# A change to a kernel

A Trainium2 kernel in raw Bass for eight cores. Each change is traced through the code before it is run; then its result is given, and at the end why.

## The inputs

From the reference program:

~~~python
kernel_name = 'mk_macaron_d1_jaxref_r8_6ba0c9'
~~~

The reference program's inputs, by name, type and shape, before any split over the cores:

~~~text
L0_attn_x: float32 [8, 512, 128]
L0_attn_w_qkv: float32 [384, 128]
L0_attn_w_out: float32 [128, 128]
L0_ffn_cn_w1: float32 [128, 128]
L0_ffn_cn_b1: float32 [128]
L0_ffn_cn_w2: float32 [128, 64]
L0_ffn_cn_b2: float32 [64]
L0_ffn_cn_w3: float32 [64, 32]
L0_ffn_cn_b3: float32 [32]
L0_ffn_cn_w4: float32 [32, 1]
L0_ffn_cn_b4: float32 [1]
L0_ffn_gc_w1: float32 [128, 64]
L0_ffn_gc_b1: float32 [64]
L0_ffn_gc_w2: float32 [64, 32]
L0_ffn_gc_b2: float32 [32]
L0_ffn_gc_w3: float32 [32, 1]
L0_ffn_gc_b3: float32 [1]
L0_ffn_adaptive_range: float32 [1]
~~~

## The kernel

This version passes the check below. Parts that the changes do not touch are left out, as marked.

~~~python
from contextlib import ExitStack
import concourse.bass as bass
from concourse import mybir
P = 128
F32 = mybir.dt.float32
BF16 = mybir.dt.bfloat16
ALU = mybir.AluOpType
ACT = mybir.ActivationFunctionType
AX_X = mybir.AxisListType.X
S, D, H = 512, 128, 16
DH = D // H
T = S // P
HALF_T = T // 2
HS = S // 2
PAIRS = H // 2
CYCLES = 3
EPS = 1e-5
BASE_COUPLING = 0.1
GF_SHARE, TF_SHARE = 0.7, 0.3
SCALE = float(DH) ** -0.5
Q_PARTS = [0, 0, 0, 1, 2, 1]
K_PARTS = [2, 1, 0, 0, 0, 1]
TERMS = len(Q_PARTS)
HC = 64
MAX_COL = TERMS * DH
QUARTER = 4
QUARTERS = H // QUARTER
VC = 32
GROUP = P // VC
GROUPS = H // GROUP
SLOTS = 8
LEAD = 3
SCORES_TIME = 46, 25
MAX_AT = (4, 13)
WARM = 12, 4, (2, 3, 2, 11), 1, 1
PV_LAG = 2
PV_AT = 1
PV_TAKE = 2
SUMS_AT = [(H - 3, 2), (H - 2, 0), (H - 2, 3)]
FILL_AT = (3, 7, 11, 15)
RING = 3
def scores_behind(n):
    span, count = SCORES_TIME
    return [j + 2 * LEAD for j in range(2 * (H - LEAD)) if j * span // count == n]
def ring_order():
    exps = []
    for first in range(0, H, GROUP):
        one, two = (range(first, first + 2), range(first + 2, first + 4))
        exps += [("exp", h, mt) for mt in range(T - 1) for h in one]
        exps += [("exp", h, mt) for mt in range(T - 1) for h in two]
        exps += [("exp", h, T - 1) for h in range(first, first + 4)]
    order = [("k", 1), ("q", 1), ("max", 0)]
    for n, item in enumerate(exps):
        if n % (T * GROUP) in MAX_AT and n // 8 + 1 < PAIRS:
            order.append(("max", n // 8 + 1))
        order.append(item)
        if n in FILL_AT:
            at = FILL_AT.index(n)
            order.append(("kq"[at % 2], 2 + at // 2))
    return order, {item: n for n, item in enumerate(order)}, {item: n for n, item in enumerate(exps)}
def slots(parts, part):
    at = [i for i, v in enumerate(parts) if v == part]
    return slice(at[0], at[-1] + 1, at[1] - at[0] if len(at) > 1 else 1)
SMALL = [("ident", 128), ("w1", 128), ("w1t", 128), ("w2", 64), ("w3", 64), ("w4", 2), ("g1", 64), ("g2", 32),
         ("g3", 128), ("sign", 128), ("b1row", 128), ("b1", 1), ("b2", 1), ("b3", 1), ("gb1", 1), ("gb2", 1), ("gb3", 1),
         ("ar", 1), ("rowsign", 1)]
LARGE = [("wqk0", 128), ("wqk1", 128), ("wv", 128), ("wo", D), ("cos", T * DH // 2), ("sin", T * DH // 2),
         ("minus_sin", T * DH // 2)]
def columns(fields):
    at, where = 0, {}
    for name, width in fields:
        where[name] = slice(at, at + width)
        at += width
    return where, at
def macaron_kernel(nc, x, small, large, out):
    with ExitStack() as ctx:
        def sb(name, shape, dt=F32):
            return ctx.enter_context(nc.sbuf_tensor(name, shape, dt))
        ps = ctx.enter_context(nc.psum_tensor("ps", [P, 8, 512], F32))
        CHAIN, ZU, GLOBAL, WARM_BANK = (0, 1), (2, 3), 4, 7
        QK_BANKS, V_BANK = (5, 6), 7
        TURN_BANKS = ((1, 7), (0, 6))
        RING_BANKS, PV_BANK, SCORE_BANK = (0, 7, 1), 6, 2
        DEN_BANKS, ON_BANKS, Y_BANKS = (4, 5), (2, 3), (0, 1)
        ring, ring_at, exp_at = ring_order()
        sw, n_small = columns(SMALL)
        lw, n_large = columns(LARGE)
        smalls, larges = sb("smalls", [P, n_small]), sb("larges", [P, n_large])
        def w(name, rows=P):
            return smalls[0:rows, sw[name]]
        def lg(name):
            return larges[:, lw[name]]
        xs = [sb(f"x{i}", [P, T, D]) for i in range(4)]
        xn = sb("xn", [P, T, D])
        tx, tw1, tw2 = sb("tx", [P, T, D]), sb("tw1", [P, T, D]), sb("tw2", [P, T, D])
        out1, out2, acc = sb("out1", [P, T, D]), sb("out2", [P, T, D]), sb("acc", [P, T, D])
        stats, mv = sb("stats", [P, T, 6]), sb("mv", [P, T, 2])
        var, rstd, minus_half = sb("var", [P, T]), sb("rstd", [P, T]), sb("minus_half", [P, T])
        xT = sb("xT", [P, 2, HS])
        z = [sb(f"z{i}", [P, T, D]) for i in range(3)]
        u1, zb = sb("u1", [P, T, D]), sb("zb", [P, T, D])
        h1, h2, h3 = sb("h1", [P, 2, HS]), sb("h2", [P, 2, P]), sb("h3", [65, 2, P])
        th, cc, nc0 = sb("th", [P, 2, 2]), sb("cc", [P, 3, 2, 2]), sb("nc0", [P, 2, 2])
        gm, gh1, gh2, gth, s0 = sb("gm", [P, 2]), sb("gh1", [64, 1]), sb("gh2", [32, 1]), sb("gth", [P, 1]), sb("s0", [P, HALF_T])
        gb3h, ar_tf, ar_gf = sb("gb3h", [P, 1]), sb("ar_tf", [P, 1]), sb("ar_gf", [P, 1])
        w1both = sb("w1both", [P, 2, D])
        half_sign = sb("half_sign", [P, D])
        ident_bf = sb("ident_bf", [P, P], BF16)
        table_probe = sb("table_probe", [P, 2])
        qk1 = sb("qk1", [P, S])
# ... lines 111 to 115 left out
        kst = sb("kst", [P, PAIRS, 2, S], BF16)
# ... lines 117 to 125 left out
        def s(name):
            if name not in sems:
                sems[name] = ctx.enter_context(nc.semaphore(name))
            return sems[name]
        for name in ("x_in0 x_in1 small_in large_in half_ready warm_ready weights_ready kst_zero vst_ready tok_ready "
                     "ident_ready gh1_ready gh1_done gh2_ready gh2_done gth_ready gth_done s0_done "
                     "qk_ready0 qk_ready1 qk1_done v_ready v_done s_ready s_used m_hi m_parts ring_ready "
                     "ring_used k_turned q_turned k_even k_odd k_filled1 k_filled2 k_filled3 q_filled pv_ready pv_used den_ready rden_done on_done onT_ready onT_done proj_ready y2_done "
# ... lines 134 to 137 left out
                for name in ("rope_mul", "rope_sum", "part0", "rest", "part1", "part2"):
                    s(f"{name}_{half}{e}")
        for a in range(2):
            for name in ("ln_stats ln_mv ln_var ln_rstd xn_done xT_ready xT_done L1_ready h1_done L2_ready h2_done L3_ready "
                         "h3_done L4_ready th_done zu_ready zb_done z0_done c_done z_done nc_done u_done out1_done out2_done state_mul "
                         "tx_done tw1_done tw2_done acc_done y_done").split():
                s(f"{name}{a}")
        x_dram = x.rearrange("(t p) d -> p t d", p=P)
        out_dram = out.rearrange("(t p) d -> p t d", p=P)
        tiles = lambda a: slice(HALF_T * a, HALF_T * a + HALF_T)
        block = ctx.enter_context(nc.Block())
        def by_head(half, e):
            return tok[:, half, e, :, 0:MAX_COL].rearrange("p h (s d) -> p h s d", d=DH)
        def dims(v):
            return v.rearrange("p (h d) -> p h d", d=DH)
        def part_slots(half, e, part):
            return by_head(half, e)[:, :, slots((Q_PARTS, K_PARTS)[e], part), :]
        def one_slot(half, e, part):
            return by_head(half, e)[:, :, (Q_PARTS, K_PARTS)[e].index(part), :]
        def turned(bank):
            return ps[:, bank, :].bitcast(BF16).rearrange("p (r c) -> p r c", r=2)
# ... lines 159 to 171 left out
        def subtract_first(engine, queue, half, e):
            queue.wait_ge(s(f"part0_{half}{e}"), 1)
            engine.tensor_tensor(dims(rest[:, half, e]), dims(rope[:, half, e]), one_slot(half, e, 0), ALU.subtract)\
                .then_inc(s(f"rest_{half}{e}"), 1)
        def subtract_second(engine, queue, half, e):
            queue.wait_ge(s(f"part1_{half}{e}"), 1)
            if half == 0 and e == 1:
                queue.wait_ge(s("tok_ready"), 2)
            engine.tensor_tensor(one_slot(half, e, 2), dims(rest[:, half, e]), one_slot(half, e, 1), ALU.subtract)\
                .then_inc(s(f"part2_{half}{e}"), 1)
        def qk_columns(v, e):
            return v.rearrange("p (t e c) -> p t e c", t=T, e=2)[:, :, e]
        @block.sync
        def _(sp):
            sp.dma_start(xs[0][:, tiles(0)], x_dram[:, tiles(0)]).then_inc(s("x_in0"), 16)
            sp.dma_start(smalls[:], small).then_inc(s("small_in"), 16)
            sp.dma_start(larges[:], large).then_inc(s("large_in"), 16)
            sp.wait_ge(s("kst_zero"), 2)
            for quarter in range(1, QUARTERS):
                sp.wait_ge(s("ring_used"), ring_at["k", quarter] + 1)
                for par in range(2):
                    rows, pairs = slice(64 * par, 64 * par + 64), slice(2 * quarter, 2 * quarter + 2)
                    sp.dma_start(kst[rows, pairs, par, :], kboth[rows, quarter % 2]).then_inc(s(f"k_filled{quarter}"), 16)
            for a in range(2):
                sp.wait_ge(s(f"y_done{a}"), 2 * HALF_T)
                sp.dma_start(out_dram[:, tiles(a)], xs[3][:, tiles(a)]).then_inc(s("out_done"), 16)
            sp.wait_ge(s("out_done"), 32)
        @block.gpsimd
        def _(pool):
            nc.gpsimd.memset(minus_half[:], -0.5).then_inc(s("half_ready"), 1)
            nc.gpsimd.memset(warm[:].bitcast(F32), 0.0).then_inc(s("warm_ready"), 1)
            def invert(call, a):
                pool.wait_ge(s(f"ln_var{a}"), call + 1)
                nc.gpsimd.tensor_tensor(rstd[:, tiles(a)], var[:, tiles(a)], minus_half[:, tiles(a)], ALU.pow)\
                    .then_inc(s(f"ln_rstd{a}"), 1)
            def twist(dst, src, a, done, signs):
                for c in range(2):
                    to, of = slice(64 * c, 64 * c + 64), slice(64 - 64 * c, 128 - 64 * c)
                    sign = signs[:, to].unsqueeze(1).to_broadcast([P, HALF_T, 64])
                    last = nc.gpsimd.tensor_tensor(dst[:, tiles(a), to], src[:, tiles(a), of], sign, ALU.mult)
                last.then_inc(s(f"{done}{a}"), 1)
            def state(n, c, a, after, turned_state, before, done):
                pool.wait_ge(s(f"c_done{a}"), CYCLES * n + c + 1)
                pool.wait_ge(s(f"{('tx_done', 'tw1_done')[c]}{a}"), n + 1)
                factor = cc[:, c, a].unsqueeze(2).to_broadcast([P, HALF_T, D])
                nc.gpsimd.tensor_tensor(after[:, tiles(a)], turned_state[:, tiles(a)], factor, ALU.mult)\
                    .then_inc(s(f"state_mul{a}"), 1)
                pool.wait_ge(s(f"state_mul{a}"), 2 * n + c + 1)
                nc.gpsimd.tensor_tensor(after[:, tiles(a)], after[:, tiles(a)], before[:, tiles(a)], ALU.add)\
                    .then_inc(s(f"{done}{a}"), 1)
            def attention_constants():
                nc.gpsimd.memset(vst[:].rearrange("p t h c -> p (t h c)"), 0.0).then_inc(s("vst_ready"), 1)
                pool.wait_ge(s("vst_ready"), 1)
                nc.gpsimd.memset(vst[:].rearrange("p t h c -> p (t h) c")[:, :, DH:DH + 1], 1.0)\
                    .then_inc(s("vst_ready"), 1)
                by_column = tok[:].rearrange("p f e h c -> p (f e h) c")
                nc.gpsimd.memset(by_column[:, :, MAX_COL:HC], 0.0).then_inc(s("tok_ready"), 1)
                pool.wait_ge(s("tok_ready"), 1)
                for half in range(2):
                    last = nc.gpsimd.memset(tok[:, half, 1, :, MAX_COL:MAX_COL + 2], 1.0)
                last.then_inc(s("tok_ready"), 1)
            def feed_forward(n):
                for a in range(2):
                    pool.wait_ge(s(f"xn_done{a}"), 2 * n + 1)
                    twist(tx, xn, a, "tx_done", w("sign"))
                if n == 0:
                    attention_constants()
                for a in range(2):
                    state(n, 0, a, out1, tx, xn, "out1_done")
                    pool.wait_ge(s(f"out1_done{a}"), n + 1)
                    twist(tw1, out1, a, "tw1_done", w("sign"))
                for a in range(2):
                    state(n, 1, a, out2, tw1, out1, "out2_done")
                    pool.wait_ge(s(f"out2_done{a}"), n + 1)
                    pool.wait_ge(s("ident_ready"), 1)
                    twist(tw2, out2, a, "tw2_done", half_sign[:])
            pool.wait_ge(s("half_ready"), 1)
            for a in range(2):
                invert(0, a)
            pool.wait_ge(s("small_in"), 16)
            feed_forward(0)
            for a in range(2):
                invert(1, a)
            pool.wait_ge(s("large_in"), 16)
            pool.wait_ge(s("qk1_done"), 1)
            for e in (1, 0):
                rotate(nc.gpsimd, pool, 1, e, qk_columns(qk1[:], e))
# ... lines 259 to 266 left out
        def _(dve):
            def token_stats(call, a, src):
                for t in range(HALF_T * a, HALF_T * a + HALF_T):
                    last = nc.vector.bn_stats(stats[:, t], src[:, t])
                last.then_inc(s(f"ln_stats{a}"), 1)
            def aggregate(call, a):
# ... lines 273 to 277 left out
                nc.vector.tensor_scalar(var[:, tiles(a)], mv[:, tiles(a), 1], EPS, None, ALU.add)\
                    .then_inc(s(f"ln_var{a}"), 1)
            def moments(call, a, src):
                token_stats(call, a, src)
                aggregate(call, a)
            def normalise(call, a, src):
                dve.wait_ge(s(f"ln_rstd{a}"), call + 1)
                for t in range(HALF_T * a, HALF_T * a + HALF_T):
                    last = nc.vector.tensor_scalar(xn[:, t], src[:, t], mv[:, t, 0:1], rstd[:, t:t + 1],
                                                   ALU.subtract, ALU.mult)
                last.then_inc(s(f"xn_done{a}"), 1)
            def first_layer(a):
                return ps[:, ZU[a], :].rearrange("p (t e d) -> p t e d", t=HALF_T, e=2)
            def take_z(n, a):
                dve.wait_ge(s(f"zu_ready{a}"), HALF_T * (n + 1))
                nc.vector.tensor_tensor(zb[:, tiles(a)], first_layer(a)[:, :, 0],
                                        w("b1row").unsqueeze(1).to_broadcast([P, HALF_T, D]), ALU.add)\
                    .then_inc(s(f"zb_done{a}"), 1)
            def coupling(n, c, a):
                it = CYCLES * n + c
                dve.wait_ge(s(f"th_done{a}"), it + 1)
                nc.vector.scalar_tensor_tensor(cc[:, c, a], th[:, a], ar_tf[:], s0[:], ALU.mult, ALU.add)\
                    .then_inc(s(f"c_done{a}"), 1)
                dve.wait_ge(s(f"c_done{a}"), it + 1)
            def next_z(n, c, a):
                if c == 0:
                    dve.wait_ge(s(f"zb_done{a}"), n + 1)
                else:
                    dve.wait_ge(s(f"u_done{a}"), n + 1)
                for k in range(HALF_T):
                    t = HALF_T * a + k
                    u = first_layer(a)[:, k, 1] if c == 0 else u1[:, t]
                    nc.vector.scalar_tensor_tensor(z[c + 1][:, t], u, cc[:, c, a, k:k + 1],
                                                   (zb, z[1])[c][:, t], ALU.mult, ALU.add).then_inc(s(f"z_done{a}"), 1)
            def next_u(n, a):
                nc.vector.tensor_copy(z[0][:, tiles(a)], first_layer(a)[:, :, 0]).then_inc(s(f"z0_done{a}"), 1)
                nc.vector.tensor_scalar(nc0[:, a], cc[:, 0, a], -1.0, None, ALU.mult).then_inc(s(f"nc_done{a}"), 1)
                dve.wait_ge(s(f"nc_done{a}"), n + 1)
                dve.wait_ge(s(f"z0_done{a}"), n + 1)
                for k in range(HALF_T):
                    t = HALF_T * a + k
                    last = nc.vector.scalar_tensor_tensor(u1[:, t], z[0][:, t], nc0[:, a, k:k + 1],
                                                          first_layer(a)[:, k, 1], ALU.mult, ALU.add)
                last.then_inc(s(f"u_done{a}"), 1)
            def add_second(n, a):
                dve.wait_ge(s(f"out2_done{a}"), n + 1)
                half = lambda v: v[:, tiles(a)].rearrange("p t d -> p (t d)")
                nc.vector.scalar_tensor_tensor(half(acc), half(out2), 0.5, half(xs[2 * n]), ALU.mult, ALU.add)\
                    .then_inc(s(f"acc_done{a}"), 1)
            def finish(n, a):
                dve.wait_ge(s(f"tw2_done{a}"), n + 1)
                dve.wait_ge(s(f"acc_done{a}"), n + 1)
                for k in range(HALF_T):
                    t = HALF_T * a + k
                    nc.vector.scalar_tensor_tensor(xs[2 * n + 1][:, t], tw2[:, t], cc[:, 2, a, k:k + 1], acc[:, t],
                                                   ALU.mult, ALU.add).then_inc(s(f"y_done{a}"), 1)
            def feed_forward(n):
                dve.wait_ge(s("gth_done"), n + 1)
                nc.vector.tensor_scalar(s0[:], gth[:].to_broadcast([P, HALF_T]), ar_gf[:], BASE_COUPLING, ALU.mult, ALU.add)\
                    .then_inc(s("s0_done"), 1)
                take_z(n, 0)
                dve.wait_ge(s("s0_done"), n + 1)
                coupling(n, 0, 0)
                next_z(n, 0, 0)
                take_z(n, 1)
                coupling(n, 0, 1)
                next_z(n, 0, 1)
                for a in range(2):
                    next_u(n, a)
                for a in range(2):
                    coupling(n, 1, a)
                    next_z(n, 1, a)
                for a in range(2):
                    add_second(n, a)
                for a in range(2):
                    coupling(n, 2, a)
                    finish(n, a)
                    if n == 0:
                        dve.wait_ge(s(f"y_done{a}"), HALF_T)
                        moments(1, a, xs[1])
            for a in range(2):
                dve.wait_ge(s(f"x_in{a}"), 16)
                moments(0, a, xs[0])
            dve.wait_ge(s("small_in"), 16)
            normalise(0, 0, xs[0])
            nc.vector.tensor_copy(w1both[:, 0], w("w1"))
            nc.vector.tensor_scalar(w1both[:, 1], w("w1t"), w("rowsign"), None, ALU.mult)
            normalise(0, 1, xs[0])
            nc.vector.tensor_scalar(ar_tf[:], w("ar"), TF_SHARE, None, ALU.mult)
            nc.vector.tensor_scalar(ar_gf[:], w("ar"), GF_SHARE, None, ALU.mult)
            nc.vector.memset(h3[64:65].rearrange("p a c -> p (a c)"), 1.0)
            nc.vector.tensor_scalar(gb3h[:], w("gb3"), 0.5, None, ALU.mult).then_inc(s("weights_ready"), 1)
            nc.vector.tensor_scalar(half_sign[:], w("sign"), 0.5, None, ALU.mult)
            nc.vector.tensor_copy(ident_bf[:], w("ident")).then_inc(s("ident_ready"), 1)
            for par in range(2):
                other = kst[64 - 64 * par:128 - 64 * par, :, par, :]
                nc.vector.memset(other.bitcast(F32), 0.0).then_inc(s("kst_zero"), 1)
            dve.wait_ge(s("weights_ready"), 1)
            feed_forward(0)
            for a in range(2):
                normalise(1, a, xs[1])
            dve.wait_ge(s("large_in"), 16)
            dve.wait_ge(s("qk_ready0"), 1)
            for e in (1, 0):
# ... lines 382 to 439 left out
        @block.scalar
        def _(act):
            act.dma_start(xs[0][:, tiles(1)], x_dram[:, tiles(1)]).then_inc(s("x_in1"), 16)
            def copy(dst, src):
                return nc.scalar.activation(dst, src, ACT.Copy)
            def chain(a, rows, n):
                return ps[0:rows, CHAIN[a], 0:n]
            def take_xT(call, a, sums):
                act.wait_ge(s(f"xT_ready{a}"), call + 1)
                nc.scalar.activation(xT[:, a], chain(a, P, HS), ACT.Copy, accum_out=gm[:, a:a + 1] if sums else None)\
                    .then_inc(s(f"xT_done{a}"), 1)
            def gelu1(it, a):
                act.wait_ge(s(f"L1_ready{a}"), HALF_T * (it + 1))
                bias = {"bias": w("b1")} if it % CYCLES == 0 else {}
                nc.scalar.activation(h1[:, a], chain(a, P, HS), ACT.Gelu, **bias).then_inc(s(f"h1_done{a}"), 1)
            def gelu2(it, a):
                act.wait_ge(s(f"L2_ready{a}"), it + 1)
                nc.scalar.activation(h2[:, a], chain(a, P, P), ACT.Gelu, bias=w("b2")).then_inc(s(f"h2_done{a}"), 1)
            def gelu3(it, a):
                act.wait_ge(s(f"L3_ready{a}"), it + 1)
                nc.scalar.activation(h3[0:64, a], chain(a, 64, P), ACT.Gelu, bias=w("b3", 64)).then_inc(s(f"h3_done{a}"), 1)
            def tanh(it, a):
                act.wait_ge(s(f"L4_ready{a}"), it + 1)
                nc.scalar.activation(th[:, a], chain(a, P, HALF_T), ACT.Tanh, scale=0.5).then_inc(s(f"th_done{a}"), 1)
            def global1(n):
                act.wait_ge(s("gh1_ready"), n + 1)
                nc.scalar.activation(gh1[:], ps[0:64, GLOBAL, 0:1], ACT.Gelu, bias=w("gb1", 64), scale=1.0 / S)\
                    .then_inc(s("gh1_done"), 1)
            def global2(n):
                act.wait_ge(s("gh2_ready"), n + 1)
                nc.scalar.activation(gh2[:], ps[0:32, GLOBAL, 0:1], ACT.Gelu, bias=w("gb2", 32)).then_inc(s("gh2_done"), 1)
            def global3(n):
                act.wait_ge(s("gth_ready"), n + 1)
                nc.scalar.activation(gth[:], ps[:, GLOBAL, 0:1], ACT.Tanh, bias=gb3h[:], scale=0.5)\
                    .then_inc(s("gth_done"), 1)
            def feed_forward(n):
                for a in range(2):
                    take_xT(2 * n, a, True)
                first = CYCLES * n
                gelu1(first, 0)
                global1(n)
                gelu1(first, 1)
                gelu2(first, 0)
                global2(n)
                gelu2(first, 1)
                gelu3(first, 0)
                global3(n)
                gelu3(first, 1)
                for a in range(2):
                    tanh(first, a)
                for it in range(first + 1, first + CYCLES):
                    gelu1(it, 0)
                    gelu2(it, 0)
                    gelu1(it, 1)
                    gelu3(it, 0)
                    gelu2(it, 1)
                    tanh(it, 0)
                    gelu3(it, 1)
                    tanh(it, 1)
            act.wait_ge(s("half_ready"), 1)
            nc.scalar.activation(table_probe[:, 0:1], minus_half[:, 0:1], ACT.Gelu)
            act.wait_ge(s("small_in"), 16)
            act.wait_ge(s("weights_ready"), 1)
            feed_forward(0)
            nc.scalar.activation(table_probe[:, 0:1], minus_half[:, 0:1], ACT.Exp)
            for a in range(2):
                take_xT(1, a, False)
            def round_part(half, e, part):
                src, ready = ((rope, "rope_sum"), (rest, "rest"))[part]
                act.wait_ge(s(f"{ready}_{half}{e}"), 1)
                n = (Q_PARTS, K_PARTS)[e].count(part)
                copy(part_slots(half, e, part),
                     dims(src[:, half, e]).unsqueeze(2).to_broadcast([P, T * H // 2, n, DH]))\
                    .then_inc(s(f"part{part}_{half}{e}"), 1)
# ... lines 514 to 567 left out
        def _(pe):
            def keep_warm(count, columns=S, bank=WARM_BANK):
                for _ in range(count):
                    nc.tensor.matmul(ps[:, bank, 0:columns], warm[:, 0:P], warm[:, 0:columns], start=True, stop=True)
            def transpose_x(call, a):
                pe.wait_ge(s(f"xn_done{a}"), call + 1)
                for k in range(HALF_T):
                    last = nc.tensor.transpose(ps[:, CHAIN[a], P * k:P * k + P], xn[:, HALF_T * a + k], w("ident"))
                last.then_inc(s(f"xT_ready{a}"), 1)
            def layer1(n, a):
                pe.wait_ge(s(f"xT_done{a}"), 2 * n + 1)
                nc.tensor.matmul(ps[:, CHAIN[a], 0:HS], w("w1"), xT[:, a], start=True, stop=True)\
                    .then_inc(s(f"L1_ready{a}"), HALF_T)
            def turn_z(n, c, a, k):
                pe.wait_ge(s(f"z_done{a}"), 2 * HALF_T * n + HALF_T * (c - 1) + k + 1)
                nc.tensor.transpose(ps[:, CHAIN[a], P * k:P * k + P], z[c][:, HALF_T * a + k], w("ident"))\
                    .then_inc(s(f"L1_ready{a}"), 1)
            def both(n, a, k):
                if k == 0:
                    pe.wait_ge(s("weights_ready"), 1)
                    if n:
                        pe.wait_ge(s(f"u_done{a}"), n)
                nc.tensor.matmul(ps[:, ZU[a], 2 * P * k:2 * P * (k + 1)], xT[:, a, P * k:P * k + P],
                                 w1both[:].rearrange("p e d -> p (e d)"), start=True, stop=True)\
                    .then_inc(s(f"zu_ready{a}"), 1)
            def layer2(it, a):
                pe.wait_ge(s(f"h1_done{a}"), it + 1)
                for k in range(HALF_T):
                    last = nc.tensor.matmul(ps[64 * k:64 * k + 64, CHAIN[a], 0:P], w("w2"), h1[:, a, P * k:P * k + P],
                                            start=True, stop=True)
                last.then_inc(s(f"L2_ready{a}"), 1)
            def layer3(it, a):
                pe.wait_ge(s(f"h2_done{a}"), it + 1)
                nc.tensor.matmul(ps[0:64, CHAIN[a], 0:P], w("w3"), h2[:, a], start=True, stop=True)\
                    .then_inc(s(f"L3_ready{a}"), 1)
            def layer4(it, a):
                pe.wait_ge(s(f"h3_done{a}"), it + 1)
                nc.tensor.matmul(ps[:, CHAIN[a], 0:HALF_T], h3[:, a], w("w4", 65), start=True, stop=True)\
                    .then_inc(s(f"L4_ready{a}"), 1)
            def global1(n):
                for a in range(2):
                    pe.wait_ge(s(f"xT_done{a}"), 2 * n + 1)
                    last = nc.tensor.matmul(ps[0:64, GLOBAL, 0:1], w("g1"), gm[:, a:a + 1], start=(a == 0), stop=(a == 1))
                last.then_inc(s("gh1_ready"), 1)
            def global2(n):
                pe.wait_ge(s("gh1_done"), n + 1)
                nc.tensor.matmul(ps[0:32, GLOBAL, 0:1], w("g2", 64), gh1[:], start=True, stop=True)\
                    .then_inc(s("gh2_ready"), 1)
            def global3(n):
                pe.wait_ge(s("gh2_done"), n + 1)
                nc.tensor.matmul(ps[:, GLOBAL, 0:1], w("g3", 32), gh2[:], start=True, stop=True)\
                    .then_inc(s("gth_ready"), 1)
            def feed_forward(n):
                for a in range(2):
                    transpose_x(2 * n, a)
                first = CYCLES * n
                layer1(n, 0)
                global1(n)
                layer1(n, 1)
                layer2(first, 0)
                global2(n)
                both(n, 0, 0)
                layer2(first, 1)
                layer3(first, 0)
                global3(n)
                both(n, 0, 1)
                layer3(first, 1)
                layer4(first, 0)
                both(n, 1, 0)
                layer4(first, 1)
                both(n, 1, 1)
                for c in range(1, CYCLES):
                    it = first + c
                    keep_warm(2, P)
                    for k in range(HALF_T):
                        turn_z(n, c, 0, k)
                    keep_warm(2, P)
                    layer2(it, 0)
                    for k in range(HALF_T):
                        turn_z(n, c, 1, k)
                    keep_warm(1, P)
                    layer3(it, 0)
                    layer2(it, 1)
                    keep_warm(1, P)
                    layer4(it, 0)
                    keep_warm(1, P)
                    layer3(it, 1)
                    keep_warm(2, P)
                    layer4(it, 1)
            pe.wait_ge(s("warm_ready"), 1)
            keep_warm(WARM[0])
            pe.wait_ge(s("small_in"), 16)
            feed_forward(0)
            keep_warm(WARM[1])
            for a in range(2):
                transpose_x(1, a)
            pe.wait_ge(s("large_in"), 16)
            both_halves = xT[:].rearrange("p a s -> p (a s)")
            def projection(bank, weights, ready):
# ... lines 667 to 746 left out
                    last = nc.tensor.transpose(ps[:, DEN_BANKS[a], P * k:P * k + P], oT[:, g, P * t:P * t + P], w("ident"))
# ... lines 748 to 751 left out
                    last = nc.tensor.transpose(ps[:, ON_BANKS[a], P * k:P * k + P], on[:, HALF_T * a + k], w("ident"))
# ... lines 753 to 798 left out
def shape_constants(np):
# ... lines 800 to 802 left out
    def by_token(v):
        return v.astype(np.float32).reshape(T, P, half).transpose(1, 0, 2).reshape(P, T * half)
    cos, sin = by_token(np.cos(ang)), by_token(np.sin(ang))
    sign = np.repeat(np.array([1, -1, -1, 1], np.float32), 32)
    return {"cos": cos, "sin": sin, "minus_sin": -sin, "ident": np.eye(P, dtype=np.float32), "sign": np.tile(sign, (P, 1)),
            "rowsign": np.repeat(np.array([-1, 1, 1, -1], np.float32), 32)[:, None]}
def kernel(L0_attn_x, L0_attn_w_qkv, L0_attn_w_out, L0_ffn_cn_w1, L0_ffn_cn_b1, L0_ffn_cn_w2, L0_ffn_cn_b2,
# ... lines 810 to 819 left out
    w1 = asarray(L0_ffn_cn_w1)
    def tall(v, width=1):
        return np.repeat(asarray(v).reshape(1, -1), P, axis=0)[:, :width]
# ... lines 823 to 828 left out
    w3 = np.zeros((P, 64), np.float32)
    w4 = np.zeros((65, 2), np.float32)
    w4[64] = asarray(L0_ffn_cn_b4)
# ... lines 832 to 834 left out
    col = lambda v, n=1: np.tile(asarray(v).reshape(-1, 1), (n, 1))
    small = fields(SMALL, {
        "ident": const["ident"], "w1": w1, "w1t": w1[np.r_[64:128, 0:64]], "w2": asarray(L0_ffn_cn_w2), "w3": w3, "w4": w4,
        "g1": asarray(L0_ffn_gc_w1), "g2": asarray(L0_ffn_gc_w2), "g3": np.repeat(asarray(L0_ffn_gc_w3), P, axis=1),
        "sign": const["sign"], "b1": col(L0_ffn_cn_b1), "b1row": tall(L0_ffn_cn_b1, D), "b2": col(L0_ffn_cn_b2, 2), "b3": col(L0_ffn_cn_b3, 2),
        "gb1": col(L0_ffn_gc_b1), "gb2": col(L0_ffn_gc_b2), "gb3": tall(L0_ffn_gc_b3),
        "ar": tall(L0_ffn_adaptive_range), "rowsign": const["rowsign"]})
# ... lines 842 to 847 left out
    dram = lambda name, shape, kind: nc.dram_tensor(name, shape, F32, kind=kind).ap()
# ... lines 849 to 854 left out
~~~

## The check

Each version is built for the chip and then run in the instruction-level simulator with its race detector on. The run must end, and the outputs must be finite and agree with the reference within bounds. A version can fail by a data race, a semaphore race, a deadlock, NaN or inf, wrong values, a read of memory that it has not written, or a refusal by the build. The simulator fills memory that was never written with NaN and refuses most reads of bytes that still belong to an earlier tile. The race detector takes semaphore waits and drains, with what follows from them, as order. Queue order serves between TensorE's matmuls and transposes, except in the row-tile case below; on another engine it does not order a compute instruction's write after an earlier compute instruction's read, whatever the distance. It also counts as data races, when nothing orders them, two engines on one PSUM bank and 32-partition quadrant, reads included; two matmuls from different row tiles of one tiling mode into one bank and quadrant; and two Pool instructions in which different Q7 cores both read or both write the same 16 partitions, the cores being counted from each operand's start partition. A wait on an engine's compute instruction covers its earlier compute instructions. Most reads of SBUF or PSUM bytes last written under another tensor's name are refused, padding included.

## Change 1, to the kernel above

~~~diff
--- before.py
+++ after.py
@@ -32,7 +32,8 @@
 LEAD = 3
 SCORES_TIME = 46, 25
 MAX_AT = (4, 13)
-WARM = 12, 4, (2, 3, 2, 11), 1, 1
+WARM = (9, 2, 1), 4, (2, 3, 2, 11), 1, 1
+CYCLE_WARM = 3, 3, 2, 1, 2, 3
 PV_LAG = 2
 PV_AT = 1
 PV_TAKE = 2
@@ -61,9 +62,10 @@
 def slots(parts, part):
     at = [i for i, v in enumerate(parts) if v == part]
     return slice(at[0], at[-1] + 1, at[1] - at[0] if len(at) > 1 else 1)
-SMALL = [("ident", 128), ("w1", 128), ("w1t", 128), ("w2", 64), ("w3", 64), ("w4", 2), ("g1", 64), ("g2", 32),
-         ("g3", 128), ("sign", 128), ("b1row", 128), ("b1", 1), ("b2", 1), ("b3", 1), ("gb1", 1), ("gb2", 1), ("gb3", 1),
-         ("ar", 1), ("rowsign", 1)]
+SMALL = [("ident", 128), ("w1", 128), ("w1t", 128), ("rowsign", 1), ("ar", 1), ("gb3", 1), ("b1", 1), ("b2", 1), ("b3", 1),
+         ("gb1", 1), ("gb2", 1), ("w2", 64), ("g1", 64), ("w3", 64), ("g2", 32), ("w4", 2), ("g3", 128), ("b1row", 128),
+         ("sign", 128)]
+FIRST_SMALL = 128 * 3 + 8
 LARGE = [("wqk0", 128), ("wqk1", 128), ("wv", 128), ("wo", D), ("cos", T * DH // 2), ("sin", T * DH // 2),
          ("minus_sin", T * DH // 2)]
 def columns(fields):
@@ -80,6 +82,7 @@
         CHAIN, ZU, GLOBAL, WARM_BANK = (0, 1), (2, 3), 4, 7
         QK_BANKS, V_BANK = (5, 6), 7
         TURN_BANKS = ((1, 7), (0, 6))
+        TH_BANKS = (5, 6)
         RING_BANKS, PV_BANK, SCORE_BANK = (0, 7, 1), 6, 2
         DEN_BANKS, ON_BANKS, Y_BANKS = (4, 5), (2, 3), (0, 1)
         ring, ring_at, exp_at = ring_order()
@@ -97,14 +100,14 @@
         stats, mv = sb("stats", [P, T, 6]), sb("mv", [P, T, 2])
         var, rstd, minus_half = sb("var", [P, T]), sb("rstd", [P, T]), sb("minus_half", [P, T])
         xT = sb("xT", [P, 2, HS])
-        z = [sb(f"z{i}", [P, T, D]) for i in range(3)]
-        u1, zb = sb("u1", [P, T, D]), sb("zb", [P, T, D])
+        z = [None] + [sb(f"z{i}", [P, T, D]) for i in (1, 2)]
+        us, zb = sb("us", [P, T, D]), sb("zb", [P, T, D])
         h1, h2, h3 = sb("h1", [P, 2, HS]), sb("h2", [P, 2, P]), sb("h3", [65, 2, P])
-        th, cc, nc0 = sb("th", [P, 2, 2]), sb("cc", [P, 3, 2, 2]), sb("nc0", [P, 2, 2])
-        gm, gh1, gh2, gth, s0 = sb("gm", [P, 2]), sb("gh1", [64, 1]), sb("gh2", [32, 1]), sb("gth", [P, 1]), sb("s0", [P, HALF_T])
-        gb3h, ar_tf, ar_gf = sb("gb3h", [P, 1]), sb("ar_tf", [P, 1]), sb("ar_gf", [P, 1])
-        w1both = sb("w1both", [P, 2, D])
-        half_sign = sb("half_sign", [P, D])
+        cc = sb("cc", [P, 3, 2, 2])
+        gm, gh1, gh2, gth = sb("gm", [P, 2]), sb("gh1", [64, 1]), sb("gh2", [32, 1]), sb("gth", [P, 1])
+        s0, s0h = sb("s0", [P, HALF_T]), sb("s0h", [P, HALF_T])
+        gb3h, ar_tf, ar_gf, ar_tfh = sb("gb3h", [P, 1]), sb("ar_tf", [P, 1]), sb("ar_gf", [P, 1]), sb("ar_tfh", [P, 1])
+        w1both = smalls[:, sw["w1"].start:sw["w1t"].stop]
         ident_bf = sb("ident_bf", [P, P], BF16)
         table_probe = sb("table_probe", [P, 2])
         qk1 = sb("qk1", [P, S])
@@ -127,7 +130,7 @@
             if name not in sems:
                 sems[name] = ctx.enter_context(nc.semaphore(name))
             return sems[name]
-        for name in ("x_in0 x_in1 small_in large_in half_ready warm_ready weights_ready kst_zero vst_ready tok_ready "
+        for name in ("x_in0 x_in1 small_in rest_in large_in half_ready warm_ready w1t_ready weights_ready kst_zero vst_ready tok_ready "
                      "ident_ready gh1_ready gh1_done gh2_ready gh2_done gth_ready gth_done s0_done "
                      "qk_ready0 qk_ready1 qk1_done v_ready v_done s_ready s_used m_hi m_parts ring_ready "
                      "ring_used k_turned q_turned k_even k_odd k_filled1 k_filled2 k_filled3 q_filled pv_ready pv_used den_ready rden_done on_done onT_ready onT_done proj_ready y2_done "
@@ -138,8 +141,8 @@
                 for name in ("rope_mul", "rope_sum", "part0", "rest", "part1", "part2"):
                     s(f"{name}_{half}{e}")
         for a in range(2):
-            for name in ("ln_stats ln_mv ln_var ln_rstd xn_done xT_ready xT_done L1_ready h1_done L2_ready h2_done L3_ready "
-                         "h3_done L4_ready th_done zu_ready zb_done z0_done c_done z_done nc_done u_done out1_done out2_done state_mul "
+            for name in ("ln_stats ln_mv ln_var ln_rstd xn_done xT_ready xT_done gm_done L1_ready h1_done L2_ready h2_done L3_ready "
+                         "h3_done L4_ready th_done zu_ready zb_done us_done c_done z_done u_done out1_done out2_done state_mul "
                          "tx_done tw1_done tw2_done acc_done y_done").split():
                 s(f"{name}{a}")
         x_dram = x.rearrange("(t p) d -> p t d", p=P)
@@ -184,7 +187,8 @@
         @block.sync
         def _(sp):
             sp.dma_start(xs[0][:, tiles(0)], x_dram[:, tiles(0)]).then_inc(s("x_in0"), 16)
-            sp.dma_start(smalls[:], small).then_inc(s("small_in"), 16)
+            sp.dma_start(smalls[:, 0:FIRST_SMALL], small[:, 0:FIRST_SMALL]).then_inc(s("small_in"), 16)
+            sp.wait_ge(s("small_in"), 16)
             sp.dma_start(larges[:], large).then_inc(s("large_in"), 16)
             sp.wait_ge(s("kst_zero"), 2)
             for quarter in range(1, QUARTERS):
@@ -231,11 +235,10 @@
                     last = nc.gpsimd.memset(tok[:, half, 1, :, MAX_COL:MAX_COL + 2], 1.0)
                 last.then_inc(s("tok_ready"), 1)
             def feed_forward(n):
-                for a in range(2):
-                    pool.wait_ge(s(f"xn_done{a}"), 2 * n + 1)
+                for a in (1, 0):
+                    pool.wait_ge(s(f"xn_done{a}"), HALF_T * (2 * n + 1))
+                for a in range(2):
                     twist(tx, xn, a, "tx_done", w("sign"))
-                if n == 0:
-                    attention_constants()
                 for a in range(2):
                     state(n, 0, a, out1, tx, xn, "out1_done")
                     pool.wait_ge(s(f"out1_done{a}"), n + 1)
@@ -243,12 +246,12 @@
                 for a in range(2):
                     state(n, 1, a, out2, tw1, out1, "out2_done")
                     pool.wait_ge(s(f"out2_done{a}"), n + 1)
-                    pool.wait_ge(s("ident_ready"), 1)
-                    twist(tw2, out2, a, "tw2_done", half_sign[:])
+                    twist(tw2, out2, a, "tw2_done", w("sign"))
+            attention_constants()
             pool.wait_ge(s("half_ready"), 1)
             for a in range(2):
                 invert(0, a)
-            pool.wait_ge(s("small_in"), 16)
+            pool.wait_ge(s("rest_in"), 16)
             feed_forward(0)
             for a in range(2):
                 invert(1, a)
@@ -283,20 +286,25 @@
             def normalise(call, a, src):
                 dve.wait_ge(s(f"ln_rstd{a}"), call + 1)
                 for t in range(HALF_T * a, HALF_T * a + HALF_T):
-                    last = nc.vector.tensor_scalar(xn[:, t], src[:, t], mv[:, t, 0:1], rstd[:, t:t + 1],
-                                                   ALU.subtract, ALU.mult)
-                last.then_inc(s(f"xn_done{a}"), 1)
+                    nc.vector.tensor_scalar(xn[:, t], src[:, t], mv[:, t, 0:1], rstd[:, t:t + 1],
+                                            ALU.subtract, ALU.mult).then_inc(s(f"xn_done{a}"), 1)
             def first_layer(a):
                 return ps[:, ZU[a], :].rearrange("p (t e d) -> p t e d", t=HALF_T, e=2)
+            def sum_tokens(n, a):
+                dve.wait_ge(s(f"xT_done{a}"), 2 * n + 1)
+                nc.vector.tensor_reduce(gm[:, a:a + 1], xT[:, a], AX_X, ALU.add).then_inc(s(f"gm_done{a}"), 1)
             def take_z(n, a):
-                dve.wait_ge(s(f"zu_ready{a}"), HALF_T * (n + 1))
-                nc.vector.tensor_tensor(zb[:, tiles(a)], first_layer(a)[:, :, 0],
-                                        w("b1row").unsqueeze(1).to_broadcast([P, HALF_T, D]), ALU.add)\
-                    .then_inc(s(f"zb_done{a}"), 1)
+                for k in range(HALF_T):
+                    dve.wait_ge(s(f"zu_ready{a}"), HALF_T * n + k + 1)
+                    last = nc.vector.tensor_tensor(zb[:, HALF_T * a + k], first_layer(a)[:, k, 0], w("b1row"), ALU.add)
+                last.then_inc(s(f"zb_done{a}"), 1)
+            def keep_u(n, a):
+                nc.vector.tensor_copy(us[:, tiles(a)], first_layer(a)[:, :, 1]).then_inc(s(f"us_done{a}"), 1)
             def coupling(n, c, a):
                 it = CYCLES * n + c
                 dve.wait_ge(s(f"th_done{a}"), it + 1)
-                nc.vector.scalar_tensor_tensor(cc[:, c, a], th[:, a], ar_tf[:], s0[:], ALU.mult, ALU.add)\
+                slope, base = (ar_tfh, s0h) if c == CYCLES - 1 else (ar_tf, s0)
+                nc.vector.scalar_tensor_tensor(cc[:, c, a], ps[:, TH_BANKS[a], 0:HALF_T], slope[:], base[:], ALU.mult, ALU.add)\
                     .then_inc(s(f"c_done{a}"), 1)
                 dve.wait_ge(s(f"c_done{a}"), it + 1)
             def next_z(n, c, a):
@@ -306,18 +314,13 @@
                     dve.wait_ge(s(f"u_done{a}"), n + 1)
                 for k in range(HALF_T):
                     t = HALF_T * a + k
-                    u = first_layer(a)[:, k, 1] if c == 0 else u1[:, t]
-                    nc.vector.scalar_tensor_tensor(z[c + 1][:, t], u, cc[:, c, a, k:k + 1],
+                    nc.vector.scalar_tensor_tensor(z[c + 1][:, t], first_layer(a)[:, k, 1], cc[:, c, a, k:k + 1],
                                                    (zb, z[1])[c][:, t], ALU.mult, ALU.add).then_inc(s(f"z_done{a}"), 1)
             def next_u(n, a):
-                nc.vector.tensor_copy(z[0][:, tiles(a)], first_layer(a)[:, :, 0]).then_inc(s(f"z0_done{a}"), 1)
-                nc.vector.tensor_scalar(nc0[:, a], cc[:, 0, a], -1.0, None, ALU.mult).then_inc(s(f"nc_done{a}"), 1)
-                dve.wait_ge(s(f"nc_done{a}"), n + 1)
-                dve.wait_ge(s(f"z0_done{a}"), n + 1)
+                dve.wait_ge(s(f"us_done{a}"), n + 1)
                 for k in range(HALF_T):
-                    t = HALF_T * a + k
-                    last = nc.vector.scalar_tensor_tensor(u1[:, t], z[0][:, t], nc0[:, a, k:k + 1],
-                                                          first_layer(a)[:, k, 1], ALU.mult, ALU.add)
+                    last = nc.vector.scalar_tensor_tensor(first_layer(a)[:, k, 1], first_layer(a)[:, k, 0], cc[:, 0, a, k:k + 1],
+                                                          us[:, HALF_T * a + k], ALU.mult, ALU.subtract, reverse1=True)
                 last.then_inc(s(f"u_done{a}"), 1)
             def add_second(n, a):
                 dve.wait_ge(s(f"out2_done{a}"), n + 1)
@@ -332,18 +335,27 @@
                     nc.vector.scalar_tensor_tensor(xs[2 * n + 1][:, t], tw2[:, t], cc[:, 2, a, k:k + 1], acc[:, t],
                                                    ALU.mult, ALU.add).then_inc(s(f"y_done{a}"), 1)
             def feed_forward(n):
+                for a in range(2):
+                    sum_tokens(n, a)
+                if n == 0:
+                    nc.vector.tensor_copy(ident_bf[:], w("ident")).then_inc(s("ident_ready"), 1)
+                    zero_other(1)
+                    dve.wait_ge(s("rest_in"), 16)
+                take_z(n, 0)
                 dve.wait_ge(s("gth_done"), n + 1)
                 nc.vector.tensor_scalar(s0[:], gth[:].to_broadcast([P, HALF_T]), ar_gf[:], BASE_COUPLING, ALU.mult, ALU.add)\
                     .then_inc(s("s0_done"), 1)
-                take_z(n, 0)
                 dve.wait_ge(s("s0_done"), n + 1)
                 coupling(n, 0, 0)
                 next_z(n, 0, 0)
+                keep_u(n, 0)
+                nc.vector.tensor_scalar(s0h[:], s0[:], 0.5, None, ALU.mult)
+                next_u(n, 0)
                 take_z(n, 1)
                 coupling(n, 0, 1)
                 next_z(n, 0, 1)
-                for a in range(2):
-                    next_u(n, a)
+                keep_u(n, 1)
+                next_u(n, 1)
                 for a in range(2):
                     coupling(n, 1, a)
                     next_z(n, 1, a)
@@ -355,24 +367,23 @@
                     if n == 0:
                         dve.wait_ge(s(f"y_done{a}"), HALF_T)
                         moments(1, a, xs[1])
+            def zero_other(par):
+                other = kst[64 - 64 * par:128 - 64 * par, :, par, :]
+                nc.vector.memset(other.bitcast(F32), 0.0).then_inc(s("kst_zero"), 1)
+            nc.vector.memset(h3[64:65].rearrange("p a c -> p (a c)"), 1.0).then_inc(s("weights_ready"), 1)
+            zero_other(0)
             for a in range(2):
                 dve.wait_ge(s(f"x_in{a}"), 16)
                 moments(0, a, xs[0])
+            for a in range(2):
+                normalise(0, a, xs[0])
             dve.wait_ge(s("small_in"), 16)
-            normalise(0, 0, xs[0])
-            nc.vector.tensor_copy(w1both[:, 0], w("w1"))
-            nc.vector.tensor_scalar(w1both[:, 1], w("w1t"), w("rowsign"), None, ALU.mult)
-            normalise(0, 1, xs[0])
+            nc.vector.tensor_scalar(w("w1t"), w("w1t"), w("rowsign"), None, ALU.mult).then_inc(s("w1t_ready"), 1)
             nc.vector.tensor_scalar(ar_tf[:], w("ar"), TF_SHARE, None, ALU.mult)
+            nc.vector.tensor_scalar(ar_tfh[:], w("ar"), TF_SHARE / 2, None, ALU.mult)
             nc.vector.tensor_scalar(ar_gf[:], w("ar"), GF_SHARE, None, ALU.mult)
-            nc.vector.memset(h3[64:65].rearrange("p a c -> p (a c)"), 1.0)
             nc.vector.tensor_scalar(gb3h[:], w("gb3"), 0.5, None, ALU.mult).then_inc(s("weights_ready"), 1)
-            nc.vector.tensor_scalar(half_sign[:], w("sign"), 0.5, None, ALU.mult)
-            nc.vector.tensor_copy(ident_bf[:], w("ident")).then_inc(s("ident_ready"), 1)
-            for par in range(2):
-                other = kst[64 - 64 * par:128 - 64 * par, :, par, :]
-                nc.vector.memset(other.bitcast(F32), 0.0).then_inc(s("kst_zero"), 1)
-            dve.wait_ge(s("weights_ready"), 1)
+            dve.wait_ge(s("weights_ready"), 2)
             feed_forward(0)
             for a in range(2):
                 normalise(1, a, xs[1])
@@ -440,14 +451,14 @@
         @block.scalar
         def _(act):
             act.dma_start(xs[0][:, tiles(1)], x_dram[:, tiles(1)]).then_inc(s("x_in1"), 16)
+            act.dma_start(smalls[:, FIRST_SMALL:], small[:, FIRST_SMALL:]).then_inc(s("rest_in"), 16)
             def copy(dst, src):
                 return nc.scalar.activation(dst, src, ACT.Copy)
             def chain(a, rows, n):
                 return ps[0:rows, CHAIN[a], 0:n]
-            def take_xT(call, a, sums):
+            def take_xT(call, a):
                 act.wait_ge(s(f"xT_ready{a}"), call + 1)
-                nc.scalar.activation(xT[:, a], chain(a, P, HS), ACT.Copy, accum_out=gm[:, a:a + 1] if sums else None)\
-                    .then_inc(s(f"xT_done{a}"), 1)
+                copy(xT[:, a], chain(a, P, HS)).then_inc(s(f"xT_done{a}"), 1)
             def gelu1(it, a):
                 act.wait_ge(s(f"L1_ready{a}"), HALF_T * (it + 1))
                 bias = {"bias": w("b1")} if it % CYCLES == 0 else {}
@@ -460,7 +471,7 @@
                 nc.scalar.activation(h3[0:64, a], chain(a, 64, P), ACT.Gelu, bias=w("b3", 64)).then_inc(s(f"h3_done{a}"), 1)
             def tanh(it, a):
                 act.wait_ge(s(f"L4_ready{a}"), it + 1)
-                nc.scalar.activation(th[:, a], chain(a, P, HALF_T), ACT.Tanh, scale=0.5).then_inc(s(f"th_done{a}"), 1)
+                nc.scalar.activation(ps[:, TH_BANKS[a], 0:HALF_T], chain(a, P, HALF_T), ACT.Tanh, scale=0.5).then_inc(s(f"th_done{a}"), 1)
             def global1(n):
                 act.wait_ge(s("gh1_ready"), n + 1)
                 nc.scalar.activation(gh1[:], ps[0:64, GLOBAL, 0:1], ACT.Gelu, bias=w("gb1", 64), scale=1.0 / S)\
@@ -473,20 +484,23 @@
                 nc.scalar.activation(gth[:], ps[:, GLOBAL, 0:1], ACT.Tanh, bias=gb3h[:], scale=0.5)\
                     .then_inc(s("gth_done"), 1)
             def feed_forward(n):
-                for a in range(2):
-                    take_xT(2 * n, a, True)
                 first = CYCLES * n
+                for a in range(2):
+                    take_xT(2 * n, a)
+                if n == 0:
+                    act.wait_ge(s("weights_ready"), 2)
+                    act.wait_ge(s("small_in"), 16)
                 gelu1(first, 0)
-                global1(n)
                 gelu1(first, 1)
                 gelu2(first, 0)
-                global2(n)
+                global1(n)
                 gelu2(first, 1)
                 gelu3(first, 0)
+                global2(n)
+                tanh(first, 0)
                 global3(n)
                 gelu3(first, 1)
-                for a in range(2):
-                    tanh(first, a)
+                tanh(first, 1)
                 for it in range(first + 1, first + CYCLES):
                     gelu1(it, 0)
                     gelu2(it, 0)
@@ -498,12 +512,10 @@
                     tanh(it, 1)
             act.wait_ge(s("half_ready"), 1)
             nc.scalar.activation(table_probe[:, 0:1], minus_half[:, 0:1], ACT.Gelu)
-            act.wait_ge(s("small_in"), 16)
-            act.wait_ge(s("weights_ready"), 1)
             feed_forward(0)
             nc.scalar.activation(table_probe[:, 0:1], minus_half[:, 0:1], ACT.Exp)
             for a in range(2):
-                take_xT(1, a, False)
+                take_xT(1, a)
             def round_part(half, e, part):
                 src, ready = ((rope, "rope_sum"), (rest, "rest"))[part]
                 act.wait_ge(s(f"{ready}_{half}{e}"), 1)
@@ -570,8 +582,8 @@
                 for _ in range(count):
                     nc.tensor.matmul(ps[:, bank, 0:columns], warm[:, 0:P], warm[:, 0:columns], start=True, stop=True)
             def transpose_x(call, a):
-                pe.wait_ge(s(f"xn_done{a}"), call + 1)
                 for k in range(HALF_T):
+                    pe.wait_ge(s(f"xn_done{a}"), HALF_T * call + k + 1)
                     last = nc.tensor.transpose(ps[:, CHAIN[a], P * k:P * k + P], xn[:, HALF_T * a + k], w("ident"))
                 last.then_inc(s(f"xT_ready{a}"), 1)
             def layer1(n, a):
@@ -584,11 +596,9 @@
                     .then_inc(s(f"L1_ready{a}"), 1)
             def both(n, a, k):
                 if k == 0:
-                    pe.wait_ge(s("weights_ready"), 1)
-                    if n:
-                        pe.wait_ge(s(f"u_done{a}"), n)
-                nc.tensor.matmul(ps[:, ZU[a], 2 * P * k:2 * P * (k + 1)], xT[:, a, P * k:P * k + P],
-                                 w1both[:].rearrange("p e d -> p (e d)"), start=True, stop=True)\
+                    pe.wait_ge(s("w1t_ready"), 1)
+                nc.tensor.matmul(ps[:, ZU[a], 2 * P * k:2 * P * (k + 1)], xT[:, a, P * k:P * k + P], w1both,
+                                 start=True, stop=True)\
                     .then_inc(s(f"zu_ready{a}"), 1)
             def layer2(it, a):
                 pe.wait_ge(s(f"h1_done{a}"), it + 1)
@@ -606,7 +616,7 @@
                     .then_inc(s(f"L4_ready{a}"), 1)
             def global1(n):
                 for a in range(2):
-                    pe.wait_ge(s(f"xT_done{a}"), 2 * n + 1)
+                    pe.wait_ge(s(f"gm_done{a}"), n + 1)
                     last = nc.tensor.matmul(ps[0:64, GLOBAL, 0:1], w("g1"), gm[:, a:a + 1], start=(a == 0), stop=(a == 1))
                 last.then_inc(s("gh1_ready"), 1)
             def global2(n):
@@ -618,44 +628,57 @@
                 nc.tensor.matmul(ps[:, GLOBAL, 0:1], w("g3", 32), gh2[:], start=True, stop=True)\
                     .then_inc(s("gth_ready"), 1)
             def feed_forward(n):
-                for a in range(2):
-                    transpose_x(2 * n, a)
                 first = CYCLES * n
-                layer1(n, 0)
+                transpose_x(2 * n, 0)
+                if n:
+                    layer1(n, 0)
+                    transpose_x(2 * n, 1)
+                else:
+                    transpose_x(2 * n, 1)
+                    layer1(n, 0)
+                layer1(n, 1)
+                if n == 0:
+                    pe.wait_ge(s("rest_in"), 16)
+                layer2(first, 0)
                 global1(n)
-                layer1(n, 1)
-                layer2(first, 0)
+                layer2(first, 1)
+                layer3(first, 0)
                 global2(n)
                 both(n, 0, 0)
-                layer2(first, 1)
-                layer3(first, 0)
+                layer4(first, 0)
                 global3(n)
                 both(n, 0, 1)
                 layer3(first, 1)
-                layer4(first, 0)
                 both(n, 1, 0)
                 layer4(first, 1)
-                both(n, 1, 1)
+                fill = CYCLE_WARM
                 for c in range(1, CYCLES):
                     it = first + c
-                    keep_warm(2, P)
+                    if c > 1:
+                        keep_warm(fill[0], P)
                     for k in range(HALF_T):
                         turn_z(n, c, 0, k)
-                    keep_warm(2, P)
+                    if c > 1:
+                        keep_warm(fill[1], P)
+                    else:
+                        both(n, 1, 1)
                     layer2(it, 0)
                     for k in range(HALF_T):
                         turn_z(n, c, 1, k)
-                    keep_warm(1, P)
+                    keep_warm(fill[2], P)
                     layer3(it, 0)
                     layer2(it, 1)
-                    keep_warm(1, P)
+                    keep_warm(fill[3], P)
                     layer4(it, 0)
-                    keep_warm(1, P)
+                    keep_warm(fill[4], P)
                     layer3(it, 1)
-                    keep_warm(2, P)
+                    keep_warm(fill[5], P)
                     layer4(it, 1)
             pe.wait_ge(s("warm_ready"), 1)
-            keep_warm(WARM[0])
+            keep_warm(WARM[0][0])
+            for a in range(2):
+                pe.wait_ge(s(f"ln_var{a}"), 1)
+                keep_warm(WARM[0][1 + a])
             pe.wait_ge(s("small_in"), 16)
             feed_forward(0)
             keep_warm(WARM[1])
~~~

### Trace

1. The hunks, in the diff's order.
 - `WARM` gains a nested tuple, and `CYCLE_WARM` is new.
 - `SMALL` is reordered, and `FIRST_SMALL` = 392 splits it into two DMAs.
 - `TH_BANKS = (5, 6)` puts tanh results in PSUM.
 - Buffers: `z[0]`, `u1`, `th`, `nc0`, `half_sign` and the `w1both` copy go. `us`, `s0h` and `ar_tfh` come, and `w1both` becomes a slice of `smalls`.
 - Semaphores: `rest_in`, `w1t_ready`, `gm_done`, `us_done` come; `z0_done`, `nc_done` go.
 - Sync and scalar queues: two `smalls` DMAs, and `larges` waits on `small_in`.
 - Pool: constants move first; `xn_done` counts tokens; `tw2` uses `sign`.
 - Vector: `normalise` increments per token; `sum_tokens` and `keep_u` are new; `take_z` works per k; `coupling` reads PSUM; `next_u` writes PSUM in place; prologue reordered.
 - Scalar: no `accum_out`; waits and `global*`/`tanh` reordered.
 - Tensor: `both`, `global1`, order of the first cycle, `both(n, 1, 1)` moved into c = 1, fills.

2. Split of `smalls`. ident, w1, w1t take 384 columns, then rowsign, ar, gb3, b1, b2, b3, gb1, gb2 take 8: 392. Does any reader of a later column miss `rest_in`? Pool waits on it before `sign`; DVE waits before `b1row`; PE waits before `layer2` (w2), g1 and the rest. Scalar uses only biases, after `small_in`. `w1both` spans w1 and w1t, adjacent at 128 to 384, so 256 columns. The removed copies are replaced by the in-place `w("w1t")` scaling, which `w1t_ready` publishes to `both`. Closed.

3. Counts. `xn_done{a}` now rises by 2 per call. Pool for n = 0 waits for 2, for n = 1 waits for 6 (calls 0, 1, 2). `transpose_x` call 0 waits for 1 and 2, call 1 for 3 and 4, call 2 for 5 and 6. `weights_ready` gets 1 from the h3 memset and 1 from `gb3h`; DVE and scalar wait for 2. `kst_zero` gets 1 from `zero_other(0)` and 1 from `zero_other(1)`, and sync waits for 2. These agree.

4. Can the reordered first cycle deadlock? PE: layer1 twice, layer2 a=0, global1 (needs `gm_done`), layer2 a=1, layer3 a=0, global2 (needs `gh1_done`), both(0,0,0), layer4 a=0, global3, both(0,0,1). Scalar: gelu1, gelu1, gelu2 a=0, global1, gelu2 a=1, gelu3 a=0, global2, tanh a=0, global3. Each scalar wait is met by a PE instruction issued before PE needs the answer: tanh a=0 needs layer4 a=0, which needs gelu3 a=0, already earlier; PE global3 needs `gh2_done`, also earlier. DVE gives `gm_done` in `sum_tokens` before any later wait. `take_z(0, 1)` needs `zu_ready1` = 2 from `both(0, 1, 1)`, placed after `turn_z(0, 1, 0, k)`, which needs `z_done0` 1 and 2; `next_z(0, 0, 0)` comes before `take_z(0, 1)` on DVE. No cycle in the printed lines.

5. `coupling` with tanh in PSUM. Scalar writes fp32 to banks 5 and 6; DVE reads them after `th_done`. Within one feed-forward the next tanh for the same a depends on `L4_ready`, which comes through `z_done`, after `c_done`; the first tanh of the next feed-forward comes through `xn_done`. One PSUM tensor input per instruction. Halving moves from `half_sign` to `ar_tfh` and `s0h` for c = 2, so tw2·cc keeps its value. `s0h` is written before later DVE waits that cover it. Closed; later users of banks 5 and 6 lie partly in `projection`, left out.

6. `next_u` in place. It writes `first_layer(a)[:, k, 1]`, which `next_z` c = 0 and `keep_u` read earlier on DVE. `dve.wait_ge(s(f"us_done{a}"), n + 1)` waits on `keep_u`, which follows `next_z`, so both reads are covered. Inputs: k,0 from PSUM and `us` from SBUF, one PSUM tensor. With the reversed subtract the result is us − c·z, matching the old u − c·z. Closed on values.

7. `take_z`, per k. It was `dve.wait_ge(s(f"zu_ready{a}"), HALF_T * (n + 1))` before the only read. It is now `dve.wait_ge(s(f"zu_ready{a}"), HALF_T * n + k + 1)` and a read of `first_layer(a)[:, k, 0]`. For n = 0, a = 0, k = 0: the wait is for 1, met by `both(0, 0, 0)`, which writes bank 2, columns 0 to 255, all 128 partitions. `both(0, 0, 1)` writes columns 256 to 511 of the same bank 2. Is the k = 0 read ordered against that write? The read requires only `zu_ready0` ≥ 1. Between the two `both` calls PE waits `h3_done0` (in `layer4`) and `gh2_done` (in `global3`); both come from scalar. Scalar's DVE-side waits up to there are `weights_ready` alone; `gh1_done` rests on `gm_done`, which precedes the `zb` read. So nothing makes PE wait for the k = 0 `zb` instruction, and nothing makes that read wait for `zu_ready0` = 2.

8. Do the different columns excuse this? The Trainium skill on PSUM says collisions count by bank and 32-partition quadrant, whatever the columns, and that a PE write against a VectorE read on one raises an error. A bank is 2 KiB, 512 fp32, so k = 0 and k = 1 share bank 2 and all four quadrants. The pair is unordered: a data race.

9. The same for a = 1. `both(0, 1, 0)` writes bank 3; `take_z(0, 1)` k = 0 waits for `zu_ready1` ≥ 1. `both(0, 1, 1)` now follows `turn_z(0, 1, 0, k)`, held by `z_done0` = 2. That increment precedes the k = 0 read on DVE and so does not cover it. A second unordered pair, in bank 3.

10. Remaining places. `sum_tokens` reads `xT` after `xT_done`; PE reads it too, which is harmless. `attention_constants` first on Pool touches `vst` and `tok`, with the same waits inside. The `us` rewrite for n = 1 comes after many DVE waits. `keep_u` and `next_z` run after `zu_ready{a}` reached 2, so PE is finished with that bank by then.

11. Weighing. Counts, the SMALL split and the in-place u close. The bank 2 pair in step 7 has no ordering path in either direction, and it is met in the first feed-forward, before the bank 3 pair. The forecast is a data race: PE's `both(0, 0, 1)` against DVE's `take_z(0, 0)` at k = 0 on PSUM bank 2.

Verdict before the run: it fails with a data race (chance of passing: 4 in 100).

### Result

The version failed with a data race.

~~~text
PsumBankConflict: PSUM bank conflict (core 0): DVE READ(ps) and the earlier PE WRITE(ps) both use PSUM bank 2, partitions 0-31, and nothing orders them: the earlier instruction is PE instruction #30 and engine DVE is only synchronized with PE instructions through #27.
Prior Instruction I-943 :  PE Matmult out=[dt.float32@ps_set+1280:[[4096, 128], [1, 256]]] in=[dt.float32@smalls_set+128:[[1002, 128], [1, 256]], dt.float32@xT_set+128:[[512, 128], [1, 128]]] start_tensor_calc=True stop_tensor_calc=True tile_size=(128, 128) tile_position=(0, 0)  update:S[zu_ready0]++1
Current Instruction I-233 : DVE TensorTensor wait:S[zu_ready0]>=1 out=[dt.float32@zb_set:[[512, 128], [1, 128]]] in=[dt.float32@ps_set+1024:[[4096, 128], [1, 128]], dt.float32@smalls_set+746:[[1002, 128], [1, 128]]] op=AluOpType.add 
~~~

## Trying a fix

Step 7 found this pair: `zu_ready0` >= 1 admits DVE I-233 once PE #27 is done, while I-943, PE #30 at `ps` offset 1280, is `both(0, 0, 1)` in the same bank 2. Step 9 gives the bank 3 twin; one wait for both matmuls mends both.

~~~diff
--- before.py
+++ after.py
@@ -295,6 +295,6 @@
                 nc.vector.tensor_reduce(gm[:, a:a + 1], xT[:, a], AX_X, ALU.add).then_inc(s(f"gm_done{a}"), 1)
             def take_z(n, a):
+                dve.wait_ge(s(f"zu_ready{a}"), HALF_T * (n + 1))
                 for k in range(HALF_T):
-                    dve.wait_ge(s(f"zu_ready{a}"), HALF_T * n + k + 1)
                     last = nc.vector.tensor_tensor(zb[:, HALF_T * a + k], first_layer(a)[:, k, 0], w("b1row"), ALU.add)
                 last.then_inc(s(f"zb_done{a}"), 1)
~~~

Both matmuls into a ZU bank now finish before either `zb` read. The wait could deadlock if PE needed DVE first: `both(0, 0, 1)` needs only `gm_done` from this stretch, and `both(0, 1, 1)` needs `z_done0`, given before `take_z(0, 1)`. The second call's matmuls follow `xn_done`, which covers the older DVE accesses. What remains is a fault in left-out attention lines, around banks 5 and 6 or the moved constants; it seems unlikely. Chance of passing: 87 in 100.

The patched version passed the check.

The run confirms that the patched version passes; it was not run on a chip. The patch cures the fault, for both values of `a`. It gives up the overlap of the k = 0 add with the second matmul, but keeps one add per k. The bank 3 half was not tested alone. Another place is PE: `both(n, a, 1)` could wait for a new count from the k = 0 add.

## Why change 1 failed

The deciding rule, in the Trainium skill's PSUM page and in the check, is that two engines must not use one bank and quadrant together, whatever the columns. Before the change, `take_z` waited for `HALF_T * (n + 1)` ahead of its one read, so both matmuls into the bank were complete by then.

A chip is likely harmed too when the accesses overlap: the skill page reports `PSUM_COLLISION` and mostly wrong data for the reader (not run here).

The trace in hindsight. Step 7 decided it, with the wait of 1, the two halves of one bank and the lack of any edge from the k = 0 `zb` read back to PE. Step 8 supplied the bank rule.

Step 9's second pair, in bank 3, is not in the message; the code supports it, and the patched version orders it by the same line, so no run shows it alone. Step 6 took the effect of `reverse1=True` on trust; the patched version keeps that line and gives right values, which settles it. Step 5 left later users of banks 5 and 6 to lines that are left out. The patched version keeps `TH_BANKS = (5, 6)` and passes, so the check finds no conflict there.

To carry over. When one wait for a whole PSUM bank is split into per-piece waits, check whether the producer's later pieces go to the same bank and quadrant with nothing to order them against the consumer's access, because disjoint columns do not separate two engines.
